# A change to a kernel

A Trainium2 kernel in raw Bass. Each change is traced through the code before it is run; then its result is given, and at the end why.

## The inputs

The reference program's inputs, by name, type and shape:

~~~text
L0_attn_a_x: float32 [16, 512, 128]
L0_attn_a_Wqk: float32 [128, 256]
L0_attn_a_bqk: float32 [256]
L0_attn_a_Wv: float32 [128, 128]
L0_attn_a_bv: float32 [128]
L0_attn_a_Wn: float32 [128, 16]
L0_attn_a_bn: float32 [16]
L0_attn_a_Wo: float32 [128, 128]
L0_attn_a_bo: float32 [128]
L0_attn_b_wq: float32 [128, 128]
L0_attn_b_bq: float32 [128]
L0_attn_b_wk: float32 [128, 128]
L0_attn_b_bk: float32 [128]
L0_attn_b_wv: float32 [128, 128]
L0_attn_b_bv: float32 [128]
L0_attn_b_wo: float32 [128, 128]
L0_attn_b_bo: float32 [128]
L0_ffn_router_w: float32 [128, 16]
L0_ffn_gate_w: float32 [16, 128, 128]
L0_ffn_up_w: float32 [16, 128, 128]
L0_ffn_down_w: float32 [16, 128, 128]
~~~

## The kernel

This version passes the check below. Parts that the changes do not touch are left out, as marked.

~~~python
from contextlib import ExitStack
import concourse.bass as bass
from concourse import mybir
F32 = mybir.dt.float32
BF16 = mybir.dt.bfloat16
I32 = mybir.dt.int32
U32 = mybir.dt.uint32
ALU = mybir.AluOpType
ACT = mybir.ActivationFunctionType
AX = mybir.AxisListType
P = 128
D = 128
H = 16
DH = D // H
GH = 4
NG = H // GH
E = 16
K = 2
B = 16
SEQ = 512
TB = SEQ // P
# ... lines 22 to 39 left out
MID = B // 2
TOPU = 6
QG = P // NG
UA = TB * NG
# ... lines 44 to 52 left out
NF = 3
def build(nc, w, out):
    ctx = ExitStack()
    with ctx:
# ... lines 57 to 94 left out
        before = sb("before", [P, P], BF16)
# ... lines 96 to 119 left out
        xnf = [sb(f"xnf{r}", [P, TB, D]) for r in range(NF)]
        xfT = sb("xfT", [P, SEQ])
# ... lines 122 to 189 left out
        pT = [sb(f"pT{n}", [P, GH, P]) for n in range(2 * NG)]
# ... lines 191 to 211 left out
        bank = [pb(f"bank{i}") for i in range(2)] + [pair[i // 2][:, i % 2, :] for i in range(2 * RING)]
        names = ("w_in w_in2 vm_zero consts1 consts2 consts3 headof_done qbias_done ms0 ms1 wnr x_in0 x_in1 bias_added " + " ".join(f"{k}_{n}" for k in ("att", "ffn") for n in "xn_ready tp_done xT_ready".split()) + " stats moments rs rstd_ready "
                 ""
                 "x1_ready logits_done lmax_done lsub_done lexp_done lsum_done linv_done top_done topi_done topf_done oneh_done "
                 "rank_done rkoh_done rk_done ohnew_done ohsum_done keep_done sbase_done soff_done sval_done sgo_done slots_ready "
# ... lines 217 to 219 left out
                 "n_done q_done k_done kv_done einv_ready qT_ready turns_ready kT_ready lefts past_done stats2 unit_w_act tok_ready vm_ready pv_done sc_done pT_ready state_done stm_ready ctxT_ready o_done "
# ... lines 221 to 233 left out
        def each_batch(eng, body):
# ... lines 235 to 240 left out
            body(B - 1, B // 2 - 1, 1, next=False, fetch=False)
        def each_batch_b(eng, body):
            body(0, 0, 0, last=False, before=False)
            body(1, 0, 1, before=False)
# ... lines 245 to 248 left out
            body(B - 1, B // 2 - 1, 1, next=False, fetch=False)
        def each_four(eng, body):
            body(0, 0, 0, 0, last=False, before=False)
            body(1, 0, 1, 1, before=False)
# ... lines 253 to 256 left out
            body(B - 1, B // 2 - 1, 1, 3, next=False, fetch=False)
# ... lines 258 to 274 left out
        def _(sp):
# ... lines 276 to 313 left out
            for e in range(E):
                sp.wait_ge(s["sc_done"], e // 2 * UA + e % 2 * (UA // 2) + 1)
# ... lines 316 to 326 left out
            def begin(seg):
# ... lines 328 to 334 left out
                if seg < 2:
                    sp.wait_ge(s["sc_done"], UA * (B - 1 + seg))
# ... lines 337 to 366 left out
        def _(pool):
# ... lines 368 to 373 left out
            pool.memset(before[:, :], 1.0)
# ... lines 375 to 388 left out
            pool.affine_select(out=before[:, :], in_=before[:, :], compare_op=ALU.is_ge, fill=0.0, base=-1,
# ... lines 390 to 409 left out
            def send(g, i, h, tiles=range(TB)):
                if 0 in tiles:
                    pool.wait_ge(s["slots_ready"], g + 1)
                area = disp[second(g)]
                if g == HALFB and 0 in tiles:
                    pool.wait_ge(s["zeroed"], 16 * (4 + E))
                for j in tiles:
                    for k in range(K):
                        pool.indirect_dma_start(
                            out=area, out_offset=bass.IndirectOffsetOnAxis(ap=sli[h][:, K * j + k:K * j + k + 1], axis=0),
                            in_=xnf[g % NF][:, j, :], in_offset=None, bounds_check=DUMMY - 1, oob_is_err=False,
                        ).then_inc(s[f"sent{h}"], 16)
            def places(b, g, h):
                cols = slice(b * TB * K, (b + 1) * TB * K)
                pool.wait_ge(s["rk_done"], g + 2)
# ... lines 425 to 446 left out
            def norm_scale(call, W):
                pool.wait_ge(s["moments"], call + 1)
                if call < CALLS:
                    pool.wait_ge(s["att_xn_ready"], min(call, B))
                    pool.wait_ge(s["ffn_xn_ready"], max(call - 3, 0))
                else:
                    pool.wait_ge(s["ffn_xn_ready"], B)
                pool.tensor_scalar(lnv[:, 0:W], mv[:, 0:W, 1], EPS, None, ALU.add).then_inc(s["rs"], 1)
                pool.tensor_scalar(negm[:, 0:W], mv[:, 0:W, 0], -1.0, None, ALU.mult)
                pool.wait_ge(s["rs"], 2 * call + 1)
                pool.tensor_tensor(rstd[:, 0:W], lnv[:, 0:W], mhalf[:, 0:W], ALU.pow).then_inc(s["rs"], 1)
                pool.wait_ge(s["rs"], 2 * call + 2)
                pool.tensor_tensor(nmr[:, 0:W], negm[:, 0:W], rstd[:, 0:W], ALU.mult).then_inc(s["rstd_ready"], 1)
# ... lines 460 to 481 left out
                for u in range(GU):
                    last = pool.tensor_copy(unit_w[g % NX][:, u, :], f_w[:, bass.ds(ex[u], 1), :].rearrange("p a n -> p (a n)"))
                last.then_inc(s["unit_w_ready"], 1)
            def masked_v(b, h, c, first=False):
                pool.wait_ge(s["tok_ready"], 2 * b + 2)
                if not first:
                    pool.wait_ge(s["pv_done"], (b - 1) * UA + GH * (c + 1))
                dst = vm[:, c, :].rearrange("p (j x) -> p j x", x=VSTEP)[:, :, 0:D].rearrange(
                    "p j (g y) -> p j g y", y=GH * DH)[:, :, :, 0:DH]
                src = toks[h][:, c, D:2 * D].rearrange("p (g j d) -> p j g d", g=NG, j=GH)
                pool.tensor_copy(dst, src).then_inc(s["vm_ready"], 1)
            def attention_a(b, u, h, last=True, next=True, fetch=True, before=True):
                if last:
                    for c in range(TB):
                        masked_v(b, h, c)
                add_bias(b, b, a_bo)
# ... lines 498 to 519 stand in the diff
            def stored(seg):
                for h in range(2):
                    pool.wait_ge(s[f"y_out{h}"], AHEAD + 16 * (seg + 1) * GRP // 2)
            for g in range(NX):
                copies(1, g)
            stored(0)
            fetch(0, 0)
            fetch(1, 1)
            def selected_rows(b):
                pool.wait_ge(s["idc_done"], b + 1)
                pool.tensor_scalar(sel[:, :], tokrow[:, :], idc[:, 0:1], None, ALU.is_equal).then_inc(s["selrow_done"], 1)
            def key_differences(n, k):
                pool.wait_ge(s["bkT_ready"], n + 1)
                pool.tensor_tensor(kTs[k][:, SEQ:], kTs[k][:, 0:HALF], kTs[k][:, HALF:SEQ], ALU.subtract).then_inc(s["kdiff_done"], 1)
            def normed(b, n, dst, kind, q, call):
                pool.wait_ge(s["rstd_ready"], call + 1)
                if kind == "ffn":
                    pool.wait_ge(s[f"sent{(n - NF) % 2}"], 16 * TB * K * ((n - NF) // 2 + 1))
# ... lines 538 to 543 left out
            def body(b, u, h, x, last=True, next=True, fetch_=True, before=True):
                if not next:
# ... lines 546 to 562 left out
                if next:
                    key_differences(b + 1, 1 - h)
                add_bias(b, b + B, b_bo)
                if before:
                    places(b - 2, b - 2 + B, h)
                    send(b - 2 + B, u - 1 + B // 2, h, (0,))
                    pair_made(26)
                    send(b - 2 + B, u - 1 + B // 2, h, (1,))
                    pair_made(29)
                    send(b - 2 + B, u - 1 + B // 2, h, (2,))
                norm_scale(b + 2 + CALLS, norm_width(b))
                if last:
                    normed(b - 1, b - 1 + B, xnf[(b - 1 + B) % NF], "ffn", 0, b + 2 + CALLS)
                if before:
                    send(b - 2 + B, u - 1 + B // 2, h, (3,))
                if fetch_:
                    normed(b + 2, b + 2 + B, xnb[(x + 2) % 4], "att", int(last), b + 2 + CALLS)
            norm_scale(CALLS, TB)
            normed(0, B, xnb[0], "att", 0, CALLS)
            norm_scale(CALLS + 1, TB)
            normed(1, B + 1, xnb[1], "att", 0, CALLS + 1)
            key_differences(0, 0)
            each_four(pool, lambda b, u, h, x, last=True, next=True, fetch=True, before=True: body(b, u, h, x, last, next, fetch, before))
            selected_rows(B - 1)
            places(B - 2, 2 * B - 2, 0)
            send(2 * B - 2, B - 1, 0)
            norm_scale(B + 2 + CALLS, TB)
            normed(B - 1, 2 * B - 1, xnf[(2 * B - 1) % NF], "ffn", 0, B + 2 + CALLS)
            places(B - 1, 2 * B - 1, 1)
            send(2 * B - 1, B - 1, 1)
# ... lines 593 to 602 left out
        def _(act):
# ... lines 604 to 608 left out
            def turned(n, kind, dst, src=bank[0]):
                act.wait_ge(s[kind + "_tp_done"], n + 1)
                act.activation(dst[:, :], src[:, :], ACT.Copy).then_inc(s[kind + "_xT_ready"], 1)
            def apply_norm(b, n, dst, kind, q, call):
                act.wait_ge(s["rstd_ready"], call + 1)
                if kind == "ffn" and n >= NF:
                    act.wait_ge(s[f"sent{(n - NF) % 2}"], 16 * TB * K * ((n - NF) // 2 + 1))
# ... lines 616 to 618 left out
                                          scale=rstd[:, at:at + 1])
                last.then_inc(s[kind + "_xn_ready"], 1)
            def route_exp(g):
                act.wait_ge(s["lsub_done"], g + 1)
                act.activation(lexp[:, :, :], lsub[:, :, :], ACT.Exp).then_inc(s["lexp_done"], 1)
            act.wait_ge(s["consts3"], 1)
            def log_scale(b):
                act.wait_ge(s["n_done"], b + 1)
                act.activation(einv[:, :], bank[3][:, :], ACT.Exp, bias=cols[:, 2:3], scale=-1.0).then_inc(s["einv_ready"], 1)
            def keys_turns(b, h):
                act.wait_ge(s["k_done"], b + 1)
                act.activation(kTs[h][:, 0:SEQ], bank[3][:, :], ACT.Identity, bias=cols[:, 1:2]).then_inc(s["kT_ready"], 1)
                act.wait_ge(s["qT_ready"], b + 1)
                for j in range(GH):
                    last = act.activation(apart[h][:, j, :], qTs[h][:, :], ACT.Copy, scale=inturn[:, j:j + 1])
                last.then_inc(s["turns_ready"], 1)
            def context_a(b):
# ... lines 636 to 652 stand in the diff
            apply_norm(0, 0, xna, "att", 0, 0)
            turned(0, "att", xnT, bank[3])
            log_scale(0)
            keys_turns(0, 0)
            apply_norm(1, 1, xna, "att", 0, 1)
            each_batch_b(act, attention_a)
            route_exp(B - 2)
            context_a(B - 1)
            def experts(seg, pieces=None):
                base, G = seg * GRP, GRP
                def xT(g):
                    act.wait_ge(s["xe_tp"], g + 1 + base)
                    act.activation(xeT[g % 2][:, :, :].rearrange("p j d -> p (j d)"), bank[2][:, :],
                                   ACT.Copy).then_inc(s["xeT_ready"], 1)
                def silu(g):
                    act.wait_ge(s["gu_done"], g + 1 + base)
                    act.activation(sg[g % 2][:, :, :].rearrange("p j n -> p (j n)"), bank[3 + 2 * (g % 2)][:, :],
# ... lines 670 to 685 left out
            def chain_a(g):
                if g == 3:
                    apply_norm(B - 1, B - 1, xnf[(B - 1) % NF], "ffn", 0, B + 2)
                if g == 4:
                    turned(B - 1, "ffn", xfT)
                if g == 5:
                    route_exp(B - 1)
# ... lines 693 to 725 left out
            def body(b, u, h, x, last=True, next=True, fetch=True, before=True):
                for n in range(PAIRS):
# ... lines 728 to 730 left out
                    if before and n == 5:
                        turned(b - 2 + B, "ffn", xfT)
                    if next and n == 7:
                        turned(b + 1 + B, "att", xnT)
                    if before and n == 9:
                        route_exp(b - 2 + B)
                    if next and 9 <= n < 13:
# ... lines 738 to 742 left out
                    if next and n == 18:
# ... lines 744 to 748 left out
            def start_b(g):
# ... lines 750 to 753 left out
                if g == 12:
                    turned(B, "att", xnT)
# ... lines 756 to 763 left out
            def pieces(g):
                if g == 0:
                    largest(B - 1)
                if g == 1:
                    turned(2 * B - 2, "ffn", xfT)
                if g == 2:
                    selected_x(B - 1)
                    route_exp(2 * B - 2)
# ... lines 772 to 777 left out
                if g == 12:
                    turned(2 * B - 1, "ffn", xfT)
                if g == 13:
                    route_exp(2 * B - 1)
# ... lines 782 to 784 left out
        def _(dve):
            dve.sem_inc(s["y_ready"], 1)
            dve.sem_inc(s["rk_done"], 1)
# ... lines 788 to 794 left out
            def batch_stats(q, b):
                for j in range(TB):
                    last = dve.bn_stats(st[:, q * TB + j, :], xs[:, b * TB + j, :])
                return last
            def row_stats(call, batches):
                if call:
                    dve.wait_ge(s["moments"], call)
                for q, b in enumerate(batches):
                    last = batch_stats(q, b)
                last.then_inc(s["stats"], 1)
            def row_aggregates(call, W):
                dve.wait_ge(s["stats"], call + 1)
                if call:
                    dve.wait_ge(s["rstd_ready"], call)
                for j in range(W):
                    last = dve.bn_aggr(mv[:, j, :], st[:, j, :])
                last.then_inc(s["moments"], 1)
            def norm(call, *batches):
                row_stats(call, batches)
                row_aggregates(call, len(batches) * TB)
            def route_max(g, at):
                lg = at[:, 0:TB * E].rearrange("p (t e) -> p t e", e=E)
                dve.wait_ge(s["logits_done"], g + 1)
                dve.tensor_reduce(lmax[:, :], lg, AX.X, ALU.max).then_inc(s["lmax_done"], 1)
                dve.wait_ge(s["lmax_done"], g + 1)
                dve.tensor_tensor(lsub[:, :, :], lg, lmax[:, :].unsqueeze(2).to_broadcast([P, TB, E]),
                                  ALU.subtract).then_inc(s["lsub_done"], 1)
# ... lines 822 to 832 left out
            def route_choice(g):
                if g:
                    dve.wait_ge(s["w_ready"], g)
                dve.wait_ge(s["lsum_done"], g + 1)
                dve.reciprocal(linv[:, :], lsum[:, :]).then_inc(s["linv_done"], 1)
                dve.wait_ge(s["topi_done"], g + 1)
                dve.tensor_copy(topf[:, :, :], top8i[:, :, 0:K]).then_inc(s["topf_done"], 1)
                dve.wait_ge(s["linv_done"], g + 1)
                dve.tensor_tensor(topw[:, :, :], top8[:, :, 0:K], linv[:, :].unsqueeze(2).to_broadcast([P, TB, K]), ALU.mult)
                dve.wait_ge(s["topf_done"], g + 1)
                for k in range(K):
                    last = dve.tensor_tensor(oneh[:, :, k, :], eiota[:, :].unsqueeze(1).to_broadcast([P, TB, E]),
                                             topf[:, :, k:k + 1].to_broadcast([P, TB, E]), ALU.is_equal)
                last.then_inc(s["oneh_done"], 1)
            def route_counts(g):
                dve.wait_ge(s["oneh_done"], g + 1)
                dve.tensor_reduce(ohnew[:, :], oneh[:, :, :, :].rearrange("p t k e -> p (k e) t"), AX.X,
                                  ALU.add).then_inc(s["ohnew_done"], 1)
                dve.scalar_tensor_tensor(out=sbase[:, :, :], in0=topf[:, :, :], scalar=float(SPAN), in1=kbase[:, :, :],
                                         op0=ALU.mult, op1=ALU.add).then_inc(s["sbase_done"], 1)
                if second(g):
                    dve.tensor_tensor(leftoh[:, :, :].rearrange("p (t k) e -> p t k e", k=K), oneh[:, :, :, :],
                                      capleft[:, :, :].unsqueeze(1).to_broadcast([P, TB, K, E]), ALU.mult).then_inc(s["lefts"], 1)
                    dve.wait_ge(s["lefts"], 2 * nth_second(g) + 1)
                    dve.tensor_reduce(left[:, :, :].rearrange("p t k -> p (t k)"), leftoh[:, :, :], AX.X,
                                      ALU.add).then_inc(s["lefts"], 1)
            def route_top(g):
                route_best(g)
                route_which(g)
                route_choice(g)
                route_counts(g)
            def route_ranks(g, at):
                dve.wait_ge(s["rank_done"], g + 1)
                dve.tensor_tensor(rkoh[:, :, :], at[:, P:2 * P].rearrange("p (t e) -> p t e", e=E),
                                  oneh[:, :, :, :].rearrange("p t k e -> p (t k) e"), ALU.mult).then_inc(s["rkoh_done"], 1)
                dve.wait_ge(s["ohnew_done"], g + 1)
                dve.tensor_tensor(ohsum[:, :], ohsum[:, :], ohnew[:, :], ALU.add).then_inc(s["ohsum_done"], 1)
                dve.wait_ge(s["rkoh_done"], g + 1)
                dve.tensor_reduce(rank[:, :, :].rearrange("p t k -> p (t k)"), rkoh[:, :, :], AX.X, ALU.add).then_inc(s["rk_done"], 1)
            dve.wait_ge(s["w_in"], 16 * 13)
            def scaled_q(b, h):
                dve.wait_ge(s["einv_ready"], b + 1)
                dve.wait_ge(s["q_done"], b + 1)
                dve.scalar_tensor_tensor(out=qTs[h][:, :], in0=bank[0][:, :], scalar=cols[:, 0:1], in1=einv[:, :],
                                         op0=ALU.add, op1=ALU.mult).then_inc(s["qT_ready"], 1)
            def k_and_v(b, h, half):
                dve.wait_ge(s["kv_done"], 2 * b + half + 1)
                dve.tensor_tensor(toks[h][:, 2 * half:2 * half + 2, :], bank[3][:, :].rearrange("p (t n) -> p t n", t=2),
                                  a_kvb[:, :].unsqueeze(1).to_broadcast([P, 2, 2 * D]), ALU.add).then_inc(s["tok_ready"], 1)
            def masked_scores(b, n, first):
                if not (first and n < 2 * NG):
                    dve.wait_ge(s["pv_done"], b * UA + n - 2 * NG + 1)
                dve.wait_ge(s["sc_done"], b * UA + n + 1)
                dve.tensor_tensor(pT[n % (2 * NG)][:, :, :], bank[4 + n % 4].rearrange("p (j t) -> p j t", j=GH),
                                  causal[:, :].unsqueeze(1).to_broadcast([P, GH, P]), ALU.mult).then_inc(s["pT_ready"], 1)
            def masked_state(b, c):
                dve.wait_ge(s["state_done"], b * (TB - 1) + c + 1)
                dve.tensor_tensor(stm[c][:, :].rearrange("p (h d) -> p h d", h=H),
                                  bank[2][:, 0:D].rearrange("p (h d) -> p h d", h=H),
                                  headof[:, :].unsqueeze(2).to_broadcast([P, H, DH]), ALU.mult).then_inc(s["stm_ready"], 1)
            def residual_a(b):
                dve.wait_ge(s["bias_added"], b + 1)
                dve.wait_ge(s["o_done"], b + 1)
                xb = xs[:, tiles_of(b), :]
                dve.tensor_tensor(xb, xb, bank[0][:, :].rearrange("p (t d) -> p t d", t=TB), ALU.add).then_inc(s["x1_ready"], 1)
                dve.wait_ge(s["x1_ready"], b + 1)
# ... lines 899 to 904 stand in the diff
                    fresh = batch_stats(int(last), b + 2)
# ... lines 906 to 950 stand in the diff
                ins.then_inc(s["tb"], 1)
                dve.wait_ge(s["tb"], links[0])
            def table_counts(seg, at):
                new = at[:, 0:K * E].rearrange("p (k e) -> p k e", k=K)
                dve.wait_ge(s["counts_done"], seg + 1)
                if seg % 2:
                    link(dve.tensor_tensor(cnt[:, :, :], new, capleft[:, :, :], ALU.min))
                else:
                    link(dve.tensor_scalar(cnt[:, :, :], new, float(CAP), None, ALU.min))
                dve.memset(ohsum[:, :], 0.0)
                dve.tensor_tensor(tailf[:, :], ebase[:, :], cnt[:, 1, :], ALU.add)
                link(dve.tensor_tensor(ntok[:, :], cnt[:, 0, :], cnt[:, 1, :], ALU.add))
                if seg % 2 == 0:
                    dve.tensor_scalar(capleft[:, :, :], cnt[:, :, :], -1.0, float(CAP), ALU.mult, ALU.add)
                link(dve.tensor_tensor(over[:, :, :], ntok[:, :].unsqueeze(2).to_broadcast([P, E, LNMAX]),
                                       mstep[:, :].unsqueeze(1).to_broadcast([P, E, LNMAX]), ALU.is_gt))
                dve.tensor_copy(tails[0:1, :], tailf[0:1, :]).then_inc(s["tables"], 1)
# ... lines 968 to 990 left out
            def table_copy(seg, at):
                dve.wait_ge(s["table_done"], seg + 1)
                dve.tensor_copy(table[seg % 2][0:1, :], at[0:1, 0:2 * UNITS]).then_inc(s["tables"], 1)
# ... lines 994 to 1013 left out
            scaled_q(0, 0)
            for half in range(2):
                k_and_v(0, 0, half)
# ... lines 1017 to 1054 left out
            def chain_a(g):
                b = B - 1
                if g == 0:
                    residual_a(b)
                    dve.wait_ge(s["moments"], B + 2)
                    batch_stats(0, b).then_inc(s["stats"], 1)
                    route_best(b - 1)
                    route_which(b - 1)
                if g == 1:
                    route_choice(b - 1)
                    route_counts(b - 1)
                    row_aggregates(B + 2, TB)
                if g == 3:
                    route_ranks(b - 1, bank[0])
                if g == 5:
                    route_max(b, bank[0])
# ... lines 1071 to 1073 left out
                if g == 7:
                    route_choice(b)
                    route_counts(b)
                if g == 8:
                    route_ranks(b, bank[0])
                if g == 9:
                    table_counts(1, bank[1])
# ... lines 1081 to 1083 left out
                if g == 11:
                    table_copy(1, bank[1])
# ... lines 1086 to 1153 left out
            def residual(b):
# ... lines 1155 to 1157 left out
                dve.tensor_tensor(xb, xb, bank[1][:, :].rearrange("p (t d) -> p t d", t=TB), ALU.add).then_inc(s["x1_ready"], 1)
                dve.wait_ge(s["x1_ready"], b + B + 1)
            def body(b, u, h, x, last=True, next=True, fetch=True, before=True):
                for n in range(PAIRS):
# ... lines 1162 to 1164 left out
                    if b == MID + 1 and n == 30:
                        table_counts(2, bank[0])
                    if b == MID + 2 and n == 1:
                        table_starts(2)
                    if b == MID + 2 and n == 2:
                        table_rows(2)
                    if b == MID + 2 and n == 30:
                        table_copy(2, bank[0])
                    if last and n == 4:
                        top_queries(b - 1)
                    if before and n == 7:
                        route_max(b - 2 + B, bank[1])
                    if last and n == 9:
                        selections(b - 1)
                    if before and n == 10:
                        route_best(b - 2 + B)
                        route_which(b - 2 + B)
                    if before and n == 11:
                        route_choice(b - 2 + B)
                        route_counts(b - 2 + B)
# ... lines 1185 to 1192 left out
                    if before and n == 21:
                        route_ranks(b - 2 + B, bank[0])
# ... lines 1195 to 1204 left out
                    if last and n == 28:
                        dve.wait_ge(s["moments"], b + 2 + CALLS)
                        batch_stats(0, b - 1).then_inc(s["stats"], 1)
                    if last and n == 29:
                        row_aggregates(b + 2 + CALLS, TB)
            def fetched_stats(b, second):
                q = TB * (b > 0)
                if not second:
                    dve.wait_ge(s["combined"], b + 3)
                    dve.wait_ge(s["moments"], b + 2 + CALLS)
                for j in ((2, 3) if second else (0, 1)):
                    last = dve.bn_stats(st[:, q + j, :], xs[:, (b + 2) * TB + j, :])
                if second:
                    last.then_inc(s["stats2" if b else "stats"], 1)
            def fetched_aggregates(b):
# ... lines 1220 to 1222 left out
                else:
                    dve.wait_ge(s["stats"], CALLS + 3)
# ... lines 1225 to 1227 left out
                if not b:
                    last.then_inc(s["moments"], 1)
            each_four(dve, body)
            def pieces(g):
# ... lines 1232 to 1236 left out
                if g == 2:
                    route_max(b - 1 + B, bank[0])
# ... lines 1239 to 1243 left out
                if g == 5:
                    route_ranks(b - 1 + B, bank[0])
# ... lines 1246 to 1254 left out
                if g == 13:
                    route_max(b + B, bank[1])
                if g == 14:
                    route_top(b + B)
                if g == 15:
                    route_ranks(b + B, bank[1])
                if g == 16:
                    table_counts(3, bank[0])
# ... lines 1263 to 1265 left out
                if g == 18:
                    table_copy(3, bank[0])
# ... lines 1268 to 1291 left out
        def _(pe):
            def turn(n, kind, src, dst=bank[0]):
                pe.wait_ge(s[kind + "_xn_ready"], n + 1)
                for j in range(TB):
                    last = pe.transpose(dst[:, j * P:(j + 1) * P], src[:, j, :], ident[:, :])
                last.then_inc(s[kind + "_tp_done"], 1)
            def logits(g, lg):
                pe.wait_ge(s["ffn_xT_ready"], g + 1)
                for j in range(TB):
                    last = pe.matmul(lg[:, j * E:(j + 1) * E], xfT[:, j * P:(j + 1) * P], rt_w[:, :], start=True, stop=True)
                last.then_inc(s["logits_done"], 1)
            def ranks(g, lg):
                pe.wait_ge(s["oneh_done"], g + 1)
                KE = K * E
                rk = lg[:, P:2 * P]
                pe.matmul(rk.rearrange("p (t n) -> p t n", n=KE), onesb[:, :],
                          ohsum[:, :].unsqueeze(1).to_broadcast([P, TB, KE]), start=True, stop=False)
                for j in range(TB - 1):
                    pe.matmul(lg[:, P + (j + 1) * KE:2 * P].rearrange("p (t n) -> p t n", n=KE), onesb[:, :],
                              oneh[:, j, :, :].rearrange("p k e -> p (k e)").unsqueeze(1).to_broadcast([P, TB - 1 - j, KE]),
                              start=False, stop=False)
                pe.matmul(rk, before[:, :], oneh[:, :, :, :].rearrange("p t k e -> p (t k e)"), start=False,
                          stop=True).then_inc(s["rank_done"], 1)
# ... lines 1315 to 1317 left out
            def project_n(b):
                pe.wait_ge(s["att_xT_ready"], b + 1)
                pe.matmul(bank[3][:, :], a_wnr[:, :], xnT[:, :], start=True, stop=True).then_inc(s["n_done"], 1)
            def project_q(b):
                pe.matmul(bank[0][:, :], a_wq[:, :], xnT[:, :], start=True, stop=True).then_inc(s["q_done"], 1)
            def project_k(b):
                pe.wait_ge(s["einv_ready"], b + 1)
                pe.matmul(bank[3][:, :], a_wk[:, :], xnT[:, :], start=True, stop=True).then_inc(s["k_done"], 1)
# ... lines 1326 to 1335 left out
            def scores_a(b, h, c, first):
                if not (first and c == 0):
                    pe.wait_ge(s["pT_ready"], b * UA + NG * c)
                for g in range(NG):
                    at = slice(QG * g, QG * (g + 1))
                    pe.matmul(bank[4 + g][:, :].rearrange("p (j t) -> p j t", j=GH), kTs[h][at, c * P:(c + 1) * P],
                              apart[h][at, :, c * P:(c + 1) * P], start=True, stop=True).then_inc(s["sc_done"], 1)
            def state(b, h, c):
                if c:
                    pe.wait_ge(s["stm_ready"], b * (TB - 1) + c)
                else:
                    pe.wait_ge(s["tok_ready"], 2 * b + 2)
                pe.matmul(bank[2][:, 0:D], toks[h][:, c, 0:D], toks[h][:, c, D:2 * D], start=(c == 0), stop=True,
                          skip_group_check=True).then_inc(s["state_done"], 1)
            def values(b, h, c):
                if c:
                    pe.wait_ge(s["stm_ready"], b * (TB - 1) + c)
                    pe.matmul(bank[1][:, c * P:(c + 1) * P], stm[c - 1][:, :], qTs[h][:, c * P:(c + 1) * P],
                              start=True, stop=False, skip_group_check=True)
                pe.wait_ge(s["pT_ready"], b * UA + NG * (c + 1))
                pe.wait_ge(s["vm_ready"], b * TB + c + 1)
                for j in range(GH):
                    for g in range(NG):
                        at = QG * g
                        last = pe.matmul(bank[1][at:at + QG, c * P:(c + 1) * P], vm[:, c, j * P + at:j * P + at + QG],
                                         pT[c % 2 * NG + g][:, j, :], start=(c == 0 and j == 0), stop=(j == GH - 1),
                                         skip_group_check=True)
                        if j == GH - 1:
                            last.then_inc(s["pv_done"], 1)
            def out_a(b):
                pe.wait_ge(s["ctxT_ready"], b + 1)
                for j in range(TB):
                    last = pe.matmul(bank[0][:, j * D:(j + 1) * D], ctxT[:, j * P:(j + 1) * P], a_wo[:, :], start=True, stop=True)
                last.then_inc(s["o_done"], 1)
            def attention_a(b, u, h, last=True, next=True, fetch=True, before=True):
                pe.wait_ge(s["kT_ready"], b + 1)
                pe.wait_ge(s["turns_ready"], b + 1)
                scores_a(b, h, 0, not last)
# ... lines 1374 to 1384 stand in the diff
                    if b == MID + 3:
# ... lines 1386 to 1410 stand in the diff
                    project_kv(b + 1, 0)
# ... lines 1412 to 1424 stand in the diff
            def table_rows(seg, at):
                pe.wait_ge(s["tb"], (11, 22, 45, 62)[seg])
                for n, src in enumerate((trow, texpc)):
                    last = pe.matmul(at[0:1, n * UNITS:(n + 1) * UNITS], src[:, 0:1], ident[:, 0:UNITS], start=True, stop=True)
                last.then_inc(s["table_done"], 1)
            turn(0, "att", xna, bank[3])
            project_n(0)
            project_q(0)
            project_k(0)
            for half in range(2):
                project_kv(0, half)
            each_batch_b(pe, attention_a)
            values(B - 1, 1, TB - 1)
            def experts(seg, pieces=None):
                base, G = seg * GRP, GRP
                if seg == 0:
# ... lines 1441 to 1463 left out
                    pe.wait_ge(s["y_ready"], g + base + 1)
                    for j in range(GT):
                        last = pe.matmul(bank[7][:, j * D:(j + 1) * D], hid[h][:, j, :], unit_w[r][:, j // UT, 2 * D:3 * D],
                                         start=True, stop=True)
                    last.then_inc(s["y_done"], 1)
                turn_x(0)
                for g in range(G):
                    if g + 1 < G:
                        turn_x(g + 1)
                    gate_up(g)
                    if g:
                        down(g - 1)
                    if pieces:
                        pieces(g)
                down(G - 1)
            def chain_a(g):
# ... lines 1480 to 1485 stand in the diff
                    ranks(b - 1, bank[0])
                if g == 4:
                    pe.wait_ge(s["rk_done"], B)
                    turn(b, "ffn", xnf[b % NF])
                if g == 5:
                    logits(b, bank[0])
                if g == 8:
                    pe.wait_ge(s["lsub_done"], B)
                    ranks(b, bank[0])
                if g == 9:
                    counts(1, bank[1])
                if g == 11:
                    table_rows(1, bank[1])
            experts(0, chain_a)
            def project_q(n):
                pe.wait_ge(s["att_xT_ready"], n + B + 1)
                pe.matmul(bank[0][:, :], b_wq[:, :], xnT[:, :], start=True, stop=True).then_inc(s["bproj_done"], 1)
            def project_k(n):
                pe.wait_ge(s["qm_ready"], n + 1)
                pe.matmul(bank[0][:, :], b_wk[:, :], xnT[:, :], start=True, stop=True).then_inc(s["bproj_done"], 1)
            def scores(b, h, n, first):
                t, j, a = n // (H // 2), n % (H // 2) // 2, n % 2
                for q in range(2):
                    if n >= RING:
                        pe.wait_ge(s["bmax_done"], 2 * (b * PAIRS + n - RING) + q + 1)
                    elif not first:
# ... lines 1512 to 1558 left out
            def body(b, u, h, x, last=True, next=True, fetch=True, before=True):
                pe.wait_ge(s["bkT_ready"], b + 1)
                pe.wait_ge(s["kdiff_done"], b + 1)
                for n in range(PAIRS):
                    scores(b, h, n, not last)
                    if last and n == 3:
                        if before:
                            pe.wait_ge(s["rk_done"], b + B - 1)
                        if b == MID + 2:
                            pe.wait_ge(s["tables"], 5)
                        if b == MID + 3:
                            pe.wait_ge(s["tables"], 6)
                        turn_largest(b - 1, 1 - h)
                    if before and n == 5:
                        pe.wait_ge(s["mTs_done"], b)
                        turn(b - 2 + B, "ffn", xnf[(b - 2 + B) % NF])
                    if before and n == 7:
                        logits(b - 2 + B, bank[1])
                    if next and n == 7:
                        if before:
                            pe.wait_ge(s["ffn_xT_ready"], b + B - 1)
                        elif last:
                            pe.wait_ge(s["mTs_done"], b)
                        turn(b + 1 + B, "att", xnb[(x + 1) % 4])
                    if last and n == 9:
                        if before:
                            pe.wait_ge(s["lsub_done"], b + B - 1)
                        spread_indices(b - 1)
                    if next and n == 9:
# ... lines 1588 to 1594 left out
                    if next and n == 17:
                        project_k(b + 1)
                    if last and n == 19:
                        turn_exp(b - 1)
                    if before and n == 21:
                        if next:
# ... lines 1601 to 1603 left out
                        ranks(b - 2 + B, bank[0])
# ... lines 1605 to 1612 left out
                    if b in (MID + 1, MID + 2) and n == 29:
                        pe.wait_ge(s["rk_done"], b + B)
                        if b == MID + 1:
# ... lines 1616 to 1618 left out
            def start_b(g):
# ... lines 1620 to 1622 left out
                if g == 12:
                    turn(B, "att", xnb[0])
                if g == 13:
                    project_q(0)
                if g == 15:
                    project_k(0)
# ... lines 1629 to 1631 left out
            def pieces(g):
                b = B - 1
                if g == 0:
                    pe.wait_ge(s["rk_done"], 2 * B - 1)
                    turn_largest(b, 1)
                if g == 1:
                    spread_indices(b)
                    pe.wait_ge(s["mTs_done"], b + 1)
                    turn(b - 1 + B, "ffn", xnf[(b - 1 + B) % NF])
                if g == 2:
                    select_x(b, xnb[3])
                    logits(b - 1 + B, bank[0])
# ... lines 1644 to 1647 left out
                if g == 5:
                    turn_exp(b)
                    ranks(b - 1 + B, bank[0])
# ... lines 1651 to 1658 left out
                if g == 12:
                    pe.wait_ge(s["rk_done"], 2 * B)
                    turn(b + B, "ffn", xnf[(b + B) % NF])
                if g == 13:
                    pe.wait_ge(s["x1_ready"], 2 * B)
                    logits(b + B, bank[1])
                if g == 15:
                    ranks(b + B, bank[1])
# ... lines 1667 to 1693 left out
~~~

## The check

Each version is built for the chip and then run in the instruction-level simulator with its race detector on. The run must end, and the outputs must be finite and agree with the reference within bounds. A version can fail by a data race, a semaphore race, a deadlock, NaN or inf, wrong values, a read of memory that it has not written, or a refusal by the build. The simulator fills memory that was never written with NaN and refuses most reads of bytes that still belong to an earlier tile. The race detector takes semaphore waits and drains, with what follows from them, as order. Queue order serves between TensorE's matmuls and transposes, except in the row-tile case below; on another engine it does not order a compute instruction's write after an earlier compute instruction's read, whatever the distance. It also counts as data races, when nothing orders them, two engines on one PSUM bank and 32-partition quadrant, reads included; two matmuls from different row tiles of one tiling mode into one bank and quadrant; and two Pool instructions in which different Q7 cores both read or both write the same 16 partitions, the cores being counted from each operand's start partition. A wait on an engine's compute instruction covers its earlier compute instructions. Most reads of SBUF or PSUM bytes last written under another tensor's name are refused, padding included.

## Change 1, to the kernel above

~~~diff
--- before.py
+++ after.py
@@ -498,22 +498,24 @@
                 if not next:
                     for g in range(NX):
                         copies(0, g)
-                if b >= 3:
+                if b >= 4:
                     for j in range(TB):
                         if j:
-                            pool.wait_ge(s["pT_ready"], b * UA + 3 * j + 3)
-                        send(b - 3, (b - 3) // 2, 1 - h, (j,))
+                            pool.wait_ge(s["pT_ready"], b * UA + 3 * j)
+                        send(b - 4, (b - 4) // 2, h, (j,))
+                if b >= 3:
+                    places(b - 3, b - 3, 1 - h)
                 norm_scale(b + 2, norm_width(b))
-                if before:
-                    places(b - 2, b - 2, h)
             norm_scale(0, TB)
             pool.wait_ge(s["vm_zero"], 1)
             for c in range(TB):
                 masked_v(0, 0, c, True)
             norm_scale(1, TB)
             each_batch_b(pool, attention_a)
+            send(B - 4, B // 2 - 2, 0)
+            places(B - 3, B - 3, 1)
+            norm_scale(B + 2, TB)
             send(B - 3, B // 2 - 2, 1)
-            norm_scale(B + 2, TB)
             for h in range(2):
                 places(B - 2 + h, B - 2 + h, h)
                 send(B - 2 + h, B // 2 - 1, h)
@@ -636,17 +638,20 @@
                 act.wait_ge(s["pv_done"], b * UA + UA)
                 act.activation(ctxT[:, :], bank[1][:, :], ACT.Copy).then_inc(s["ctxT_ready"], 1)
             def attention_a(b, u, h, last=True, next=True, fetch=True, before=True):
-                if before:
-                    route_exp(b - 2)
                 if last:
                     context_a(b - 1)
+                if before:
+                    turned(b - 2, "ffn", xfT)
                 if next:
                     turned(b + 1, "att", xnT, bank[3])
                     log_scale(b + 1)
+                if before:
+                    route_exp(b - 2)
                 if next:
                     keys_turns(b + 1, 1 - h)
                 if last:
                     apply_norm(b - 1, b - 1, xnf[(b - 1) % NF], "ffn", 0, b + 2)
+                if not next:
                     turned(b - 1, "ffn", xfT)
                 if fetch:
                     apply_norm(b + 2, b + 2, xna, "att", int(last), b + 2)
@@ -899,6 +904,22 @@
             def attention_a(b, u, h, last=True, next=True, fetch=True, before=True):
                 call = b + 2
                 W = TB * (int(last) + int(fetch))
+                for g in range(NG):
+                    masked_scores(b, g, not last)
+                masked_state(b, 0)
+                if b >= 3:
+                    route_choice(b - 3)
+                    route_counts(b - 3)
+                for g in range(NG):
+                    masked_scores(b, NG + g, not last)
+                if before:
+                    route_max(b - 2, bank[0])
+                if b >= 3:
+                    route_ranks(b - 3, bank[0])
+                if b == MID + 2:
+                    table_counts(0, bank[0])
+                if b == MID + 3:
+                    table_copy(0, bank[0])
                 if fetch:
                     dve.wait_ge(s[f"x_in{h}"], 16 * (u + 2))
                     dve.wait_ge(s["moments"], call)
@@ -906,45 +927,35 @@
                     if not last:
                         fresh.then_inc(s["stats"], 1)
                 for g in range(NG):
-                    masked_scores(b, g, not last)
+                    masked_scores(b, 2 * NG + g, not last)
+                masked_state(b, 1)
+                if last:
+                    residual_a(b - 1)
+                    dve.wait_ge(s["moments"], call)
+                    batch_stats(0, b - 1).then_inc(s["stats"], 1)
+                if next:
+                    scaled_q(b + 1, 1 - h)
+                row_aggregates(call, W)
+                for g in range(NG // 2):
+                    masked_scores(b, 3 * NG + g, not last)
+                if next:
+                    k_and_v(b + 1, 1 - h, 0)
+                for g in range(NG // 2, NG):
+                    masked_scores(b, 3 * NG + g, not last)
+                masked_state(b, 2)
                 if before:
                     route_best(b - 2)
                     route_which(b - 2)
-                masked_state(b, 0)
-                if b == MID + 2:
-                    table_counts(0, bank[0])
-                if b == MID + 3:
-                    table_copy(0, bank[0])
-                for g in range(NG):
-                    masked_scores(b, NG + g, not last)
-                if last:
-                    residual_a(b - 1)
-                if before:
-                    route_choice(b - 2)
-                    route_counts(b - 2)
-                if last:
-                    dve.wait_ge(s["moments"], call)
-                    batch_stats(0, b - 1).then_inc(s["stats"], 1)
-                if before:
-                    route_ranks(b - 2, bank[0])
-                for g in range(NG):
-                    masked_scores(b, 2 * NG + g, not last)
-                masked_state(b, 1)
-                if next:
-                    scaled_q(b + 1, 1 - h)
-                row_aggregates(call, W)
-                if next:
-                    k_and_v(b + 1, 1 - h, 0)
-                for g in range(NG):
-                    masked_scores(b, 3 * NG + g, not last)
-                masked_state(b, 2)
                 if next:
                     k_and_v(b + 1, 1 - h, 1)
                 if b == MID + 2:
                     table_starts(0)
                     table_rows(0)
-                if last:
+                if not next:
+                    route_choice(b - 2)
+                    route_counts(b - 2)
                     route_max(b - 1, bank[0])
+                    route_ranks(b - 2, bank[0])
             links = [0]
             def link(ins):
                 links[0] += 1
@@ -1374,11 +1385,28 @@
                 if last:
                     values(b - 1, 1 - h, TB - 1)
                 state(b, h, 0)
+                if before:
+                    pe.wait_ge(s["qT_ready"], b + 1)
+                    turn(b - 2, "ffn", xnf[(b - 2) % NF])
                 if next:
                     turn(b + 1, "att", xna, bank[3])
+                scores_a(b, h, 1, not last)
+                if before:
+                    logits(b - 2, bank[0])
+                if b >= 3:
+                    ranks(b - 3, bank[0])
+                if last:
+                    pe.wait_ge(s["ctxT_ready"], b)
+                values(b, h, 0)
+                if next:
+                    project_n(b + 1)
+                scores_a(b, h, 2, not last)
+                state(b, h, 1)
                 if last:
                     if before:
                         pe.wait_ge(s["lsub_done"], b - 1)
+                    if b >= 3:
+                        pe.wait_ge(s["rk_done"], b - 1)
                     if b == MID + 2:
                         counts(0, bank[0])
                         pe.wait_ge(s["tables"], 1)
@@ -1386,25 +1414,12 @@
                         table_rows(0, bank[0])
                         pe.wait_ge(s["tables"], 2)
                     out_a(b - 1)
-                scores_a(b, h, 1, not last)
-                if last:
-                    pe.wait_ge(s["ctxT_ready"], b)
-                values(b, h, 0)
-                if next:
-                    project_n(b + 1)
-                scores_a(b, h, 2, not last)
-                state(b, h, 1)
-                if before:
-                    pe.wait_ge(s["x1_ready"], b)
-                    ranks(b - 2, bank[0])
                 values(b, h, 1)
                 if next:
-                    if before:
-                        pe.wait_ge(s["rk_done"], b)
-                    elif last:
+                    project_k(b + 1)
+                    if last:
                         pe.wait_ge(s["x1_ready"], b)
                     project_q(b + 1)
-                    project_k(b + 1)
                 scores_a(b, h, 3, not last)
                 state(b, h, 2)
                 if next:
@@ -1412,13 +1427,11 @@
                 values(b, h, 2)
                 if next:
                     project_kv(b + 1, 1)
-                if last:
-                    if next:
-                        pe.wait_ge(s["qT_ready"], b + 2)
-                    else:
-                        pe.wait_ge(s["rk_done"], b)
+                else:
+                    pe.wait_ge(s["x1_ready"], b)
                     turn(b - 1, "ffn", xnf[(b - 1) % NF])
                     logits(b - 1, bank[0])
+                    ranks(b - 2, bank[0])
             def counts(seg, at):
                 pe.wait_ge(s["ohsum_done"], END[seg])
                 pe.matmul(at[:, 0:K * E], onesb[:, :], ohsum[:, :], start=True, stop=True).then_inc(s["counts_done"], 1)
@@ -1480,6 +1493,7 @@
                 b = B - 1
                 if g == 0:
                     pe.wait_ge(s["lsub_done"], b)
+                    pe.wait_ge(s["rk_done"], b)
                     out_a(b)
                 if g == 2:
                     pe.wait_ge(s["x1_ready"], B)
~~~

### Trace

1. The hunks, in the diff's order.
 - Pool `attention_a`: `send` drops from batch b-3 to b-4, with parity `h`; `places` drops from b-2 to b-3. Touches `sli`, `xnf`, `slots_ready`, `sent{h}`, `pT_ready`. The tail gains `send(B - 4, ...)` and `places(B - 3, ...)`.
 - ACT `attention_a`: `turned(b - 2, "ffn", xfT)` goes near the start and `route_exp(b - 2)` after `log_scale`. Touches bank 0, `xfT`, `lexp`.
 - DVE `attention_a`: reordered. `route_choice/counts/ranks` are for b-3, `route_max` for b-2, and `route_best/which(b - 2)` come last. Touches bank 0, `pT`, `stm`, `oneh`, `lsub`.
 - PE `attention_a`: `turn(b - 2)`, `logits(b - 2)` and `ranks(b - 3)`, all in bank 0, move early; `out_a` moves after `state(b, h, 1)`; `project_k` precedes `project_q`.
 - PE end of batch: the ffn turn, logits and ranks run only for `not next`.
 - PE `chain_a`: `out_a(b)` also waits `rk_done` at b.

2. Pool: does `send(b-4)` match `places` and the `xnf` ring? At b=4, `send(0, 0, h=0)` waits `slots_ready` 1. `places(0, 0, 1-h)` ran at b=3 with 1-h=0, so the parity agrees. At b=15, `send(11, 5, 1)` is right. The tail sends 12, places 13, sends 13, then handles 14 and 15. All batches are covered once.
 ACT's `apply_norm(b - 1)` at b=4 writes `xnf[0]` and waits `sent0` for 16*TB*K = 128, which are the eight DMAs of batch 0 sent at b=4. The `sent{(n - NF) % 2}` wait closes reuse of the ring.

3. Can that wait hang? Tile j=3 at b=4 waits `pT_ready` b*UA+9, the first score of chunk 2. DVE reaches it after `route_max(b-2)` and `route_ranks(b-3)`, neither of which needs `apply_norm(b-1)`. Pool's `places(b-3)` waits `rk_done` b-1. The initial increment makes `rk_done` 1, so `route_ranks(0)` makes 2 and at b=3 the wait is for 2. That is met in the same batch. `norm_scale(b+2)` then waits `moments` b+3, which `row_aggregates(call)` supplies; DVE's row aggregates wait only for `rstd_ready` b+2 from the previous call. This closes.

4. ACT: does `turned(b - 2)` overwrite `xfT` while PE still reads it? It waits `ffn_tp_done` b-1, posted by a turn that PE issues after `logits(b - 3)` of the previous batch. A wait on PE's instruction covers its earlier ones, so the old reads are over.
 `route_exp(b - 2)` waits `lsub_done` b-1, and DVE's `route_best/which(b-3)`, the previous batch's readers of `lexp`, precede that increment on DVE. Closed as far as printed; the bodies of `route_best` and `route_which` are left out.

5. PE entry to bank 0 in a middle batch, b=5. The last use of bank 0 in batch 4 is `project_q(5)`, read by `scaled_q(5)`. The added `pe.wait_ge(s["qT_ready"], b + 1)` waits for 6, which is that read, so `turn(3)` is ordered. `logits(3, bank[0])` then waits `ffn_xT_ready` 4, posted by ACT's read of bank 0 in `turned(3)`. This closes as well.
 Bank 3: `turn(6, att)` follows `state(b, h, 0)`, which waits `tok_ready` 2b+2, posted after `k_and_v` reads the bank. Closed.

6. Next in PE's order:
 `logits(b - 2, bank[0])`
 `if b >= 3: ranks(b - 3, bank[0])`.
 Logits posts `logits_done` b-1. DVE then runs `route_max(b - 2, bank[0])`, whose head is `dve.wait_ge(s["logits_done"], g + 1)`, and its `tensor_reduce` and `tensor_tensor` read bank 0 columns 0:64 on all partitions. The `ranks` matmuls write columns 128:256 of the same bank on all partitions. Is the rank write held until the logits read has finished?

7. Test at b=3, the first trip. The only wait inside `ranks(0)` is `pe.wait_ge(s["oneh_done"], g + 1)`, value 1. That comes from `route_choice(0)`, which DVE issues after `masked_state(b, 0)` and ahead of the chunk-1 `masked_scores`, hence before `route_max(1)`. So it orders nothing against `route_max(1)`. No `lsub_done` wait lies between `logits` and `ranks`; the first one, `pe.wait_ge(s["lsub_done"], b - 1)`, comes later, before `out_a`.
 From the other side, does DVE wait for `rank_done` before `route_max`? `rank_done` is waited only in `route_ranks(b - 3, bank[0])`, which comes after `route_max(b - 2, bank[0])`. The chunk-1 `masked_scores` before it wait `sc_done` up to b*UA+8 and, from `pv_done`, the previous values; those PE instructions all precede `logits`. Neither direction is ordered.

8. Do disjoint columns save it? The Trainium skill's PSUM page states that a TensorE write and a VectorE read in one bank and 32-partition quadrant collide even on disjoint columns, and that guards must be by bank and quadrant. Logits and ranks both cover all four quadrants, so no quadrant separates them. The removed text did have a fence: `ranks(b - 2)` stood behind `lsub_done` at `out_a` and then `pe.wait_ge(s["x1_ready"], b)`. In `chain_a`, `ranks(b, bank[0])` has `pe.wait_ge(s["lsub_done"], B)` directly ahead. The moved call kept no such wait. This is a conflict on bank 0 from b=3 on.

9. The last trip, b=15, repeats the shape at the end: `logits(b - 1, bank[0])` then `ranks(b - 2, bank[0])`, against `route_max(b - 1, bank[0])`. There DVE issues `route_choice(b-2)` before `route_max(b-1)`, and the `oneh_done` wait again permits the rank write beside the read. Second site, same fault.

10. Remaining: out projection. `out_a(b-1)` waits `lsub_done` b-1 and, from b=3, `rk_done` b-1, so both DVE reads precede its write. `project_q(b+1)` waits `x1_ready` b, after `residual_a(b-1)` read bank 0. Closed.
 Tables: at b=10, `counts(0, bank[0])` follows `rk_done` 9, hence `route_ranks(7)`, and MID is 8, so the first half's eight batches are in `ohsum`. `table_counts(0)` clears it after `counts_done`. Closed, apart from the value of `END[0]`, which is left out.

11. Could a hang come before b=3? At b=2, PE does `turn(0)` after `qT_ready` 3, given in batch 1, and `ffn_xn_ready` 1, from ACT in batch 1. `logits(0)` needs `turned(0)`, which follows `context_a(1)` and needs `pv_done` 32, from `values(1, 3)` already issued at b=2. `route_max(0)` follows. `project_k(3)` needs `einv_ready` 4, which needs `project_n(3)`, issued earlier; `project_q(3)` needs `residual_a(1)`, fed by `out_a(1)`. No cycle appears.

12. Weighing. The bank-0 overlap of `ranks(b - 3)` with `route_max(b - 2)` has no order in either direction at b=3, and the rank matmuls stand directly behind the logits that release DVE. No hang was found ahead of it. The end-of-loop site is met later. The forecast is a data race by PSUM bank conflict; the left-out waits inside `route_best` and `route_which` do not lie between the two accesses.

Verdict before the run: it fails with a data race (chance of passing: 5 in 100).

### Result

The version failed with a data race.

~~~text
PsumBankConflict: PSUM bank conflict (core 0): DVE READ(bank0) and the earlier PE WRITE(bank0) both use PSUM bank 6, partitions 0-31, and nothing orders them: the earlier instruction is PE instruction #344 and engine DVE is only synchronized with PE instructions through #339.
Prior Instruction I-20184 :  PE Matmult out=[dt.float32@bank0_set+128:[[512, 128], [1, 128]]] in=[dt.bfloat16@oneh_set:[[128, 128], [1, 128]], dt.bfloat16@before_set:[[128, 128], [1, 128]]] start_tensor_calc=False stop_tensor_calc=True tile_size=(128, 128) tile_position=(0, 0)  update:S[rank_done]++1
Current Instruction I-13648 : DVE TensorReduce wait:S[logits_done]>=2 out=[dt.float32@lmax_set:[[4, 128], [1, 4]]] in=[dt.float32@bank0_set:[[512, 128], [16, 4], [1, 16]]] op=AluOpType.max axis=AxisListType.X  update:S[lmax_done]++1
~~~

## Trying a fix

Steps 6 to 9 found this. `logits_done` >= 2 marks `route_max(1)` at b=3; PE #339 closes its logits, and #340 to #344 are the five matmuls of `ranks(0)`, the last posting `rank_done`. Each moved ranks call needs the `lsub_done` of the preceding logits, at both sites.

~~~diff
--- before.py
+++ after.py
@@ -1395,4 +1395,5 @@
                     logits(b - 2, bank[0])
                 if b >= 3:
+                    pe.wait_ge(s["lsub_done"], b - 1)
                     ranks(b - 3, bank[0])
                 if last:
@@ -1432,4 +1433,5 @@
                     turn(b - 1, "ffn", xnf[(b - 1) % NF])
                     logits(b - 1, bank[0])
+                    pe.wait_ge(s["lsub_done"], b)
                     ranks(b - 2, bank[0])
             def counts(seg, at):
~~~

`lsub_done` at b-1, and at b in the last batch, follows both bank-0 reads of `route_max`, so the rank writes come after them. The risk is a hang, but DVE waits for `rank_done` only after `route_max`, whose earlier waits need PE work issued before the logits, and ACT posts `ffn_xT_ready` without needing the ranks. What remains is a fault that the first one hid, perhaps in left-out waits around `places` or the tables. Chance of passing: 85 in 100.

The patched version passed the check.

The patch cures the fault: PE now waits at both sites until `route_max` has read bank 0. It gives up the overlap of the ranks with `route_max`, and also holds the PE work behind them. From b=3 the later `lsub_done` wait before `out_a` is redundant; b=2 still needs it. The run tested both hunks together, so the one at b=15 is not proven alone. The argument against a hang also rested on left-out lines, among them those that post `w_ready`, `lsum_done` and `topi_done`, for which `route_choice` waits; the pass settles that for the simulator. The patched version was not run on a chip.

## Why change 1 failed

PSUM accesses by two engines need an order per bank and quadrant, as the check counts them, not per column. Before the change, `lsub_done` b-1 and then `x1_ready` b stood ahead of `ranks(b - 2, bank[0])`. The moved `ranks(b - 3, bank[0])` had behind the logits only its own `oneh_done` wait, which DVE meets before `route_max` reads the bank.

Results on a chip would be harmed when the two overlap: the Trainium skill's PSUM page says such accesses are not arbitrated, raise `PSUM_COLLISION` and mostly return wrong data to the reader. Not run on a chip.

The trace in hindsight. The forecast was right. Step 7 decided it, and the message names the pair it traced.

Step 3 is false in "wait only for `rstd_ready` b+2": with call = b+2, `row_aggregates` also waits for `stats` call + 1, that is b+3. DVE posts that itself earlier in the batch, so the conclusion is unharmed.

Step 4 rests on the left-out bodies of `route_best` and `route_which`, and step 10 on the left-out `END[0]`; both are marked there. That the patched version passed settles these doubts for the simulator.

Step 9's second site, at b=15, was not reached in the failing version's run; the patched version adds a wait there too.

To carry over. When a change lets two engines use one PSUM bank and 32-partition quadrant, reads included, check for an order between the two whole accesses, by a wait or by what follows from one, since disjoint columns do not separate them. Here either PE waits for the read, or DVE waits for the rank writes before reading.
